# A change to a kernel

A Trainium2 kernel in Tile for eight cores. Each change is traced through the code before it is run; then its result is given, and at the end why.

## The inputs

From the reference program:

~~~python
kernel_name = 'mk_conv_attn_hybrid_d2_conv_nchw256_52d0c3'
~~~

The reference program's inputs, by name, type and shape, before any split over the cores:

~~~text
x: bfloat16 [1, 256, 48, 48]
L0_conv_Wq: bfloat16 [256, 256]
L0_conv_bq: bfloat16 [256]
L0_conv_Wk: bfloat16 [256, 256]
L0_conv_bk: bfloat16 [256]
L0_conv_Wv: bfloat16 [256, 256]
L0_conv_bv: bfloat16 [256]
L0_conv_Wo: bfloat16 [256, 256]
L0_conv_bo: bfloat16 [256]
L1_attn_W0: bfloat16 [256, 256]
L1_attn_b0: bfloat16 [256]
L1_attn_Ws: bfloat16 [256, 64]
L1_attn_bs: bfloat16 [64]
L1_attn_Wqkv: bfloat16 [256, 768]
L1_attn_bqkv: bfloat16 [768]
L1_attn_Wout: bfloat16 [256, 256]
L1_attn_bout: bfloat16 [256]
L1_ffn_Wg: bfloat16 [256, 8]
L1_ffn_bg: bfloat16 [8]
L1_ffn_W1: bfloat16 [8, 256, 1024]
L1_ffn_b1: bfloat16 [8, 1024]
L1_ffn_W2: bfloat16 [8, 1024, 256]
L1_ffn_b2: bfloat16 [8, 256]
~~~

## The kernel

This version passes the check below. Parts that the changes do not touch are left out, as marked.

~~~python
from contextlib import ExitStack
import concourse.bass as bass
import concourse.tile as tile
from concourse import mybir
from concourse.masks import make_identity
ACT = mybir.ActivationFunctionType
ALU = mybir.AluOpType
AX = mybir.AxisListType
F32 = mybir.dt.float32
BF = mybir.dt.bfloat16
I32 = mybir.dt.int32
U32 = mybir.dt.uint32
PSUM = bass.MemoryType.PSUM
GROUPS = [list(range(8))]
NPX = 2304
CAP = 128
LIMIT = 2.0 * (8.0 * 60.0) ** 2 / 1.05
T = 288
NQ = 1152
TT = 96
QT = 9
NSLOT = 81
SH = 256
XCH = ((0, 448, 288), (448, 704, 448), (1152, 704, 448), (1856, 448, 288))
def input_shard_spec():
    return {}
def kernel(tc, ins, outs):
    nc = tc.nc
    X = ins["x"].rearrange("a c h w -> (a c) (h w)")
    OUT = outs[0].rearrange("a c h w -> (a c) (h w)")
    w = {k: ins[k][:] for k in ins}
    def vec(name):
        return w[name].rearrange("(a n) -> a n", a=1)
    with tc.tile_pool(name="const", bufs=1) as cp, tc.tile_pool(name="work", bufs=1) as wk, tc.tile_pool(name="psT", bufs=1, space=PSUM) as pt:
        def pj(shape, dt=F32):
            return pt.tile(shape, dt, name="pj", tag="pj")
        dum = wk.tile([1, 2], F32, name="dum")
        nc.vector.memset(dum[:], 0.0)
        nc.scalar.activation(dum[:, 1:2], dum[:, 0:1], ACT.Exp)
        rows_e = cp.tile([6, 128], BF, name="rows_e")
        nc.scalar.dma_start(out=rows_e[0:2, :], in_=w["L0_conv_bk"].rearrange("(a n) -> a n", n=128))
        nc.scalar.dma_start(out=rows_e[2:6, :].rearrange("p (d n) -> p d n", d=2), in_=w["L0_conv_bq"].rearrange("(a b n) -> a b n", b=1, n=64).broadcast_to([4, 2, 64]))
        bvb = cp.tile([128, 256], BF, name="bvb")
        nc.scalar.dma_start(out=bvb[:], in_=vec("L0_conv_bv").broadcast_to([128, 256]))
        nhalf = cp.tile([128, 3, 1], F32, name="nhalf")
        nc.vector.memset(nhalf[:], -0.5)
        xs = cp.tile([128, 2, NPX], BF, name="xs")
        for off, n, a in XCH:
            nc.sync.dma_start(out=xs[:, :, off:off + n], in_=X[:, off:off + n].rearrange("(k p) n -> p k n", p=128))
        wz = cp.tile([128, 512], BF, name="wz")
        nc.vector.memset(wz[:], 0.0)
        idb = cp.tile([128, 128], BF, name="idb")
        make_identity(nc, idb[:])
        gm = cp.tile([128, 16, 8], F32, name="gm")
# ... lines 55 to 57 left out
        def load2(name, n, eng):
            t = cp.tile([128, 2, n], BF, name="ld_" + name)
            eng.dma_start(out=t[:], in_=w[name].rearrange("(k p) n -> p k n", p=128))
            return t
# ... lines 62 to 65 left out
        gmb = cp.tile([128, 128], F32, name="gmb")
        nc.gpsimd.tensor_scalar_mul(gmb[:], gm[:].rearrange("p a b -> p (a b)"), (NPX - n_act) / NPX)
        pid = nc.sync.partition_id()
        xo = cp.tile([128, 2, T], BF, name="xo")
        nc.sync.dma_start(out=xo[:], in_=X[:, bass.ds(pid * T, T)].rearrange("(k p) n -> p k n", p=128))
        xk = cp.tile([128, 2, SH], BF, name="xk")
        nc.sync.dma_start(out=xk[:], in_=X[:, bass.ds(pid * SH + SH, SH)].rearrange("(k p) n -> p k n", p=128))
        ones = cp.tile([128, 128], BF, name="ones")
        nc.gpsimd.memset(ones[:], 1.0)
        kvo = cp.tile([128, 2, 516], BF, name="kvo")
        kva = cp.tile([128, 18, 516], BF, name="kva")
        kvs, kvg = kva[:, 0:2], [kva[:, 2:10], kva[:, 10:18]]
        def vview(t, i):
            return t[:, i, 256:516].rearrange("p (h d) -> p h d", h=4)
# ... lines 80 to 88 left out
        rows = cp.tile([68, 128], BF, name="rows")
# ... lines 90 to 92 left out
        def loadrow(name, n):
            t = cp.tile([1, n], BF, name="row_" + name)
            nc.sync.dma_start(out=t[:], in_=vec(name))
            return t
        bob = cp.tile([TT, 256], BF, name="bob")
        nc.sync.dma_start(out=bob[:], in_=vec("L0_conv_bo").broadcast_to([TT, 256]))
        boutb = cp.tile([64, 256], BF, name="boutb")
        nc.sync.dma_start(out=boutb[:], in_=vec("L1_attn_bout").broadcast_to([64, 256]))
        xt = cp.tile([TT, 3, 256], F32, name="xt")
        xob = cp.tile([128, 2, T], F32, name="xob")
        bs_r = loadrow("L1_attn_bs", 64)
        bqkv_r = loadrow("L1_attn_bqkv", 768)
        bgb = cp.tile([TT, 8], BF, name="bgb")
        nc.sync.dma_start(out=bgb[:], in_=vec("L1_ffn_bg").broadcast_to([TT, 8]))
        b2n = cp.tile([8, 256], BF, name="b2n")
        nc.sync.dma_start(out=b2n[:], in_=w["L1_ffn_b2"])
        w1 = cp.tile([128, 8, 2, 1024], BF, name="w1")
        w2 = cp.tile([128, 8, 8, 256], BF, name="w2")
        junk = wk.tile([128, 512], BF, name="junk")
        stc = wk.tile([128, 4], F32, name="stc")
        aacc = [wk.tile([128, 2], F32, name="aacc%d" % c) for c in range(len(XCH) - 1)] + [stc[:, 2:4]]
        nblk = sum((n + 511) // 512 for _, n, _ in XCH)
        b0st = wk.tile([128, nblk, 6], F32, name="b0st")
        b1st = wk.tile([128, len(XCH), 6], F32, name="b1st")
        st1 = wk.tile([128, 2], F32, name="st1")
        xn = cp.tile([128, 2, 2 * SH + T], BF, name="xn")
        qd = cp.tile([128, QT, 4, 32], BF, name="qd")
        qdf = qd[:].rearrange("p t h n -> p (t h n)")
        wqT = cp.tile([128, 2, 4, 128], BF, name="wqT")
        wkT = cp.tile([128, 2, 256], BF, name="wkT")
        wvT = cp.tile([128, 2, 256], BF, name="wvT")
        woT = cp.tile([128, 2, 256], BF, name="woT")
        w0T = cp.tile([128, 2, 256], BF, name="w0T")
        cole = cp.tile([128, 6], F32, name="cole")
        cols = cp.tile([128, 64], F32, name="cols")
        b0c = cp.tile([128, 2], BF, name="b0c")
        boc = cp.tile([128, 2], F32, name="boc")
        wsr = cp.tile([128, 2, 64], BF, name="wsr")
        wsf = cp.tile([128, 2, 64], BF, name="wsf")
        wgf = cp.tile([128, 2, 8], BF, name="wgf")
        bws = cp.tile([1, 64], BF, name="bws")
        bwsb = cp.tile([TT, 64], F32, name="bwsb")
        wq2 = cp.tile([128, 2, 768], BF, name="wq2")
        bq2r = cp.tile([1, 768], BF, name="bq2r")
        woutm = cp.tile([128, 2, 4, 256], BF, name="woutm")
        mask4 = cp.tile([128, 4, 64], BF, name="mask4")
        osb = wk.tile([128, QT, 64], BF, name="osb")
        sel0 = cp.tile([8, 128], BF, name="sel0")
        iot = cp.tile([TT, 3, 8], F32, name="iot")
        cap = cp.tile([TT, CAP], BF, name="cap")
        ut = cp.tile([TT, TT], BF, name="ut")
        idw = cp.tile([TT, 3, TT + 8], BF, name="idw")
        idf = cp.tile([128, 128], F32, name="idf")
        engines = {mybir.EngineType.PE, mybir.EngineType.Activation, mybir.EngineType.DVE}
        po_ = tc.tile_pool(name="psO", bufs=1, space=PSUM, side="right")
        po = po_.__enter__()
        with tc.tile_pool(name="psA", bufs=2, space=PSUM) as pa, tc.tile_pool(name="pexp", bufs=7) as pe:
            def big(shape=(128, 2, 512), dt=F32):
                return pa.tile(list(shape), dt, name="s", tag="s")
            def warm(n, ps, rhs):
                for _ in range(n):
                    nc.tensor.matmul(ps[:, 0, 0:rhs.shape[-1]], wz[:, 0:128], rhs, start=True, stop=True)
            def transpose_w(dst, src, eng, ps):
                for co in range(2):
                    for ci in range(2):
                        nc.tensor.transpose(ps[:, ci, co * 128:(co + 1) * 128], src[:, co, ci * 128:(ci + 1) * 128], idb[:])
                eng(dst[:], ps[:])
            def proj_k(ps, off, co):
                for k in range(2):
                    nc.tensor.matmul(ps, wkT[:, k, co * 128:(co + 1) * 128], xn[:, k, off:off + SH], start=k == 0, stop=k == 1)
            def evac_k(dst, ps, co, eng):
                out, in_ = dst[:, :, co * 128:(co + 1) * 128], ps.rearrange("p (a n) -> p a n", a=2)
                if eng is nc.scalar:
                    nc.scalar.activation(out, in_, ACT.Identity, bias=cole[:, co:co + 1])
                else:
                    eng.tensor_scalar_add(out, in_, cole[:, co:co + 1])
            def proj_v(dst, ps, off):
                for i in range(2):
                    for k in range(2):
                        nc.tensor.matmul(ps[:, i * 256:(i + 1) * 256], xn[:, k, off + i * 128:off + (i + 1) * 128], wvT[:, k, :], start=k == 0, stop=k == 1)
                for i in range(2):
                    nc.vector.tensor_tensor(vview(dst, i)[:, :, 0:64], ps[:, i * 256:(i + 1) * 256].rearrange("p (h d) -> p h d", h=4), bvb[:].rearrange("p (h d) -> p h d", h=4), ALU.add)
# ... lines 175 to 189 left out
            def key_tile(i):
                return kva[:, i, :]
            ss = {}
            def ob(b, shape=(128, 512), dt=F32):
                return po.tile(list(shape), dt, name="o%d" % b, tag="o%d" % b)
            with tc.manual_schedule(engines=engines):
# ... lines 196 to 226 left out
                gs = wk.tile([128, 2, 2], F32, name="gs")
                ve = wk.tile([128, 2, 1], F32, name="gve")
                gr = wk.tile([128, 2, 1], F32, name="gr")
# ... lines 230 to 239 left out
                gm_ = wk.tile([128, 2, 1], F32, name="gnm")
# ... lines 241 to 298 left out
            def wo_T():
                wop = wk.tile([128, 2, 256], BF, name="wop")
                for co in range(2):
                    nc.vector.tensor_copy(wop[:, co, :].rearrange("p (m a d) -> p m a d", a=2, m=2), wo_n[:, co, :].rearrange("p (a m d) -> p m a d", a=2, m=2))
                ps = pj([128, 2, 256], BF)
                for co in range(2):
                    for m in range(2):
                        nc.tensor.transpose(ps[:, m, co * 128:(co + 1) * 128], wop[:, co, m * 128:(m + 1) * 128], idb[:])
                nc.vector.tensor_copy(woT[:], ps[:])
            ksq = xs[:].rearrange("p k n -> p (k n)").rearrange("p (i n) -> p i n", n=256)
            qsq = wk.tile([128, NQ], BF, name="qsq")
            halves = cp.tile([128, 2], BF, name="halves")
            flag = wk.tile([1, 1], I32, name="flag")
            nrm = wk.tile([128, 2], F32, name="nrm")
            nps = []
            def squares():
                nc.gpsimd.memset(halves[:], 0.0)
                for r in range(2):
                    nc.gpsimd.memset(halves[r * 64:(r + 1) * 64, r:r + 1], 1.0)
                nc.gpsimd.tensor_tensor(qsq[:], qdf, qdf, ALU.mult)
                nc.gpsimd.tensor_tensor(ksq[:, 0:2], kvs[:, :, 0:256], kvs[:, :, 0:256], ALU.mult)
                for a in range(2):
                    nc.gpsimd.tensor_tensor(ksq[:, 2 + 8 * a:10 + 8 * a], kvg[a][:, :, 0:256], kvg[a][:, :, 0:256], ALU.mult)
            def norms(part):
                if part == 0:
                    nps.append(pj([128, 128]))
                    for t in range(QT):
                        nc.tensor.matmul(nps[0][:, 72 + t:73 + t], qsq[:, t * 128:(t + 1) * 128], ones[:, 0:1], start=True, stop=True)
                for i in range(6 * part, 6 * part + 6):
                    for co in range(2):
                        nc.tensor.matmul(nps[0][:, 4 * i + 2 * co:4 * i + 2 * co + 2], ksq[:, i, co * 128:(co + 1) * 128], halves[:], start=True, stop=True)
                if part == 2:
                    nc.vector.tensor_reduce(nrm[:, 0:1], nps[0][:, 0:72], AX.X, ALU.max)
                    nc.vector.tensor_reduce(nrm[:, 1:2], nps[0][:, 72:81], AX.X, ALU.max)
            def bound():
                ps = pj([1, 2, 128])
                for c in range(2):
                    nc.tensor.matmul(ps[:, c, :], nrm[:, c:c + 1], idf[:], start=True, stop=True)
                m2 = wk.tile([1, 2, 1], F32, name="m2")
                nc.vector.tensor_reduce(m2[:], ps[:], AX.X, ALU.max)
                pr = wk.tile([1, 1], F32, name="pr")
                nc.vector.tensor_tensor(pr[:], m2[:, 0, :], m2[:, 1, :], ALU.mult)
                nc.vector.tensor_single_scalar(flag[:], pr[:], LIMIT, ALU.is_le)
            def fold_s():
                ps = pj([128, 2, 64])
                for c in range(2):
                    for k in range(2):
                        nc.tensor.matmul(ps[:, c, :], w0T[:, k, c * 128:(c + 1) * 128], ws_n[:, k, :], start=k == 0, stop=k == 1)
                nc.vector.tensor_copy(wsr[:], ps[:])
            def center(dst, src, n):
                ps = pj([128, 1, n])
                for k in range(2):
                    nc.tensor.matmul(ps[:, 0, :], ones[:], src[:, k, :], start=k == 0, stop=k == 1)
                nc.vector.scalar_tensor_tensor(dst[:], ps[:].broadcast_to([128, 2, n]), -1.0 / 256, src[:], ALU.mult, ALU.add)
            def fold_bs():
                ps = pj([1, 64])
                for k in range(2):
                    nc.tensor.matmul(ps[:], b0c[:, k:k + 1], ws_n[:, k, :], start=k == 0, stop=k == 1)
                nc.vector.tensor_tensor(bws[:], ps[:], bs_r[:], ALU.add)
                ps = pj([TT, 64])
                nc.tensor.matmul(ps[:], ones[0:1, 0:TT], bws[:], start=True, stop=True)
                nc.vector.tensor_copy(bwsb[:], ps[:])
            def fold_qkv(c, m):
                ps = pj([128, 384])
                for k in range(2):
                    nc.tensor.matmul(ps[:], w0T[:, k, c * 128:(c + 1) * 128], wqkv_n[:, k, m * 384:(m + 1) * 384], start=k == 0, stop=k == 1)
                nc.vector.tensor_copy(wq2[:, c, m * 384:(m + 1) * 384], ps[:])
            def fold_bq(m):
                ps = pj([1, 384])
                for k in range(2):
                    nc.tensor.matmul(ps[:], b0c[:, k:k + 1], wqkv_n[:, k, m * 384:(m + 1) * 384], start=k == 0, stop=k == 1)
                nc.vector.tensor_tensor(bq2r[:, m * 384:(m + 1) * 384], ps[:], bqkv_r[:, m * 384:(m + 1) * 384], ALU.add)
            def late_cols():
                ps = pj([128, 68], BF)
                nc.tensor.transpose(ps[:], rows[:], idb[:68, :68])
                nc.vector.tensor_copy(cols[:], ps[:, 0:64])
                nc.vector.tensor_copy(b0c[:], ps[:, 64:66])
                nc.vector.tensor_copy(boc[:], ps[:, 66:68])
                for c in range(2):
                    nc.gpsimd.tensor_scalar(xob[:, c, :], xo[:, c, :], boc[:, c:c + 1], None, ALU.add)
            def residual():
                ps = pj([TT, 3, 256], BF)
                for i in range(3):
                    for k in range(2):
                        nc.tensor.transpose(ps[:, i, k * 128:(k + 1) * 128], xo[:, k, i * TT:(i + 1) * TT], idb[:])
                for i in range(3):
                    nc.vector.tensor_tensor(xt[:, i, :], ps[:, i, :], bob[:], ALU.add)
            def late_const():
# ... lines 387 to 396 left out
                iot_i = cp.tile([TT, 8], I32, name="iot_i")
# ... lines 398 to 400 left out
                cap_i = cp.tile([TT, CAP], I32, name="cap_i")
# ... lines 402 to 415 left out
            with tc.manual_schedule(engines=engines):
                for n in range(NSLOT):
                    p = pe.tile([128, 2, 512], BF, name="p")
# ... lines 419 to 425 left out
            with tc.If(safe < 1):
                mx = wk.tile([128, QT, 1], F32, name="gmx")
                mt = wk.tile([128, QT, 1], F32, name="gmt")
                nc.vector.memset(mx[:], -3.0e38)
                kc = wk.tile([128, 1, 256], BF, name="kc")
# ... lines 431 to 439 left out
                nm = wk.tile([128, 2, 64], BF, name="nm")
# ... lines 441 to 445 left out
                nmt = wk.tile([128, 1, 128], BF, name="nmt")
                nc.vector.tensor_copy(nmt[:, 0, :], ps[:])
                pick = wk.tile([128, QT, 128], BF, name="pick")
# ... lines 449 to 455 left out
                kh = wk.tile([128, 1, 128], BF, name="kh")
                vh = wk.tile([128, 1, 130], BF, name="vh")
                with tc.For_i(0, 18, 1) as t:
                    with tc.For_i(0, 2, 1) as co:
                        nc.vector.tensor_copy(kh[:], kva[:, bass.ds(t, 1), bass.ds(co * 128, 128)])
                        nc.vector.tensor_copy(vh[:], kva[:, bass.ds(t, 1), bass.ds(co * 130 + 256, 130)])
                        for c in (0, 4, 8):
# ... lines 463 to 469 left out
                            p = pe.tile([128, 2, 512], BF, name="p")
# ... lines 471 to 476 left out
        with tc.tile_pool(name="psU", bufs=1, space=PSUM) as pu, tc.tile_pool(name="ffn", bufs=2) as fp, ExitStack() as late_pools:
            tk = [pu.tile([128, 512], F32, name="tk%d" % i, tag="tk%d" % i) for i in range(2)]
            accs = [pj([128, 512]), pu.tile([128, 512], F32, name="pu", tag="pu")]
            turns = {"m": 0, "h": 0}
            def pm(shape, dt=F32):
                return pb.tile(shape, dt, name="m", tag="m")
            def ph(shape, dt=F32):
                turns["p"] = turns.get("p", 0) + 1
                return (pu, pb)[turns["p"] % 2].tile(shape, dt, name="hp", tag="hp", bufs=1)
            def warm2(n, ps=None):
                if ps is None:
                    ps = ph([128, 256])[:]
                for _ in range(n):
                    nc.tensor.matmul(ps, wz[:, 0:128], wz[:, 0:256], start=True, stop=True)
            def ti(i):
                return tk[i // 2][0:TT, (i % 2) * 256:(i % 2) * 256 + 256]
            def tok(i):
                return slice(i * TT, (i + 1) * TT)
            def add_t(i, lhsT, rhs, stop=False):
                nc.tensor.matmul(ti(i), lhsT, rhs, start=False, stop=stop, skip_group_check=True)
            def add_c(c, lhsT, rhs, start=False):
                nc.tensor.matmul(accs[c][:, 0:T], lhsT, rhs, start=start, stop=False, skip_group_check=True)
            def stats(st, mv, r, split=False):
                def fin(i):
                    if split and i == 2:
                        nc.vector.tensor_tensor(r[:, i, :], mv[:, i, 0:1], mv[:, i, 0:1], ALU.mult)
                        nc.vector.scalar_tensor_tensor(r[:, i, :], mv[:, i, 1:2], 1e-5, r[:, i, :], ALU.add, ALU.subtract)
                    else:
                        nc.vector.bn_aggr(mv[:, i, :], st[:, i, :])
                        nc.vector.tensor_scalar_add(r[:, i, :], mv[:, i, 1:2], 1e-5)
                    nc.gpsimd.tensor_tensor(r[:, i, :], r[:, i, :], nhalf[0:TT, i, :], ALU.pow)
# ... lines 508 to 510 left out
                if split:
                    nc.scalar.activation(junk[0:TT, 0:256], ti(2), ACT.Copy, scale=1.0 / 256, accum_out=mv[:, 2, 0:1])
                    nc.scalar.activation(junk[0:TT, 0:256], ti(2), ACT.Square, scale=1.0 / 16, accum_out=mv[:, 2, 1:2])
                else:
                    nc.vector.bn_stats(st[:, 2, :], ti(2))
                fin(1)
                fin(2)
            def turn(dst, src, eng, i, pool):
                ps = pool([128, 2, TT], BF)
                for k in range(2):
                    nc.tensor.transpose(ps[:, k, :], src[:, i, k * 128:(k + 1) * 128], idb[:TT, :TT])
                return lambda: eng(dst[:, :, tok(i)], ps[:])
            vcopy, scopy = nc.vector.tensor_copy, nc.scalar.copy
            with tc.manual_schedule(engines=engines):
                for t, n in ((tk[0], 512), (tk[1], 256), (accs[0], T), (accs[1], T)):
                    nc.tensor.matmul(t[:, 0:n], wz[:, 0:128], wz[:, 0:n], start=True, stop=True, skip_group_check=True)
                warm2(6, pu.tile([128, 256], F32, name="hp", tag="hp", bufs=1)[:])
                rd = wk.tile([128, QT, 1], F32, name="rd")
                os_ = wk.tile([128, 7, 65], F32, name="os")
                f = "p a b -> p (a b)"
                o2 = o[2][:, 0:130].rearrange("p (j d) -> p j d", d=65)
                nc.scalar.copy(os_[:].rearrange(f), o[1][:, 0:455])
                scopy(tk[0][0:TT, :], xt[:, 0:2, :].rearrange("p a b -> p (a b)"))
                scopy(ti(2), xt[:, 2, :])
                for c in range(2):
                    scopy(accs[c][:, 0:T], xob[:, c, :])
                nc.vector.tensor_tensor(os_[:].rearrange(f), o[0][:, 0:455], os_[:].rearrange(f), ALU.add)
                nc.vector.reciprocal(rd[:, 0:7], os_[:, :, 64:65])
                nc.vector.reciprocal(rd[:, 7:9], o2[:, :, 64:65])
                nc.vector.tensor_tensor(osb[:, 0:7], os_[:, :, 0:64], rd[:, 0:7].broadcast_to([128, 7, 64]), ALU.mult)
                nc.vector.tensor_tensor(osb[:, 7:9], o2[:, :, 0:64], rd[:, 7:9].broadcast_to([128, 2, 64]), ALU.mult)
            po_.__exit__(None, None, None)
            pb = late_pools.enter_context(tc.tile_pool(name="psB", bufs=2, space=PSUM, side="right"))
            with tc.manual_schedule(engines=engines):
                oT = wk.tile([128, 2, QT, 32], BF, name="oT")
                for i in range(3):
                    ps = (pm, pm, ph)[i]([128, 3, 2, 32])
                    for t in range(3):
                        for a in range(2):
                            nc.tensor.matmul(ps[a * 64:(a + 1) * 64, t].rearrange("p m n -> p (m n)"), osb[:, 3 * i + t, :], idb[:, a * 64:(a + 1) * 64], start=True, stop=True)
                    (vcopy, scopy, vcopy)[i](oT[:, :, 3 * i:3 * i + 3, :].rearrange("p m t n -> p t m n"), ps[:])
                for i in range(3):
                    for k in range(2):
# ... lines 554 to 557 left out
                st1_ = wk.tile([TT, 3, 6], F32, name="ln1s")
                mv1 = wk.tile([TT, 3, 2], F32, name="ln1m")
                r1 = wk.tile([TT, 3, 1], F32, name="ln1r")
                stats(st1_, mv1, r1)
                x1 = wk.tile([TT, 3, 256], BF, name="x1")
                tT = wk.tile([128, 2, T], BF, name="tT")
                sl = wk.tile([TT, 3, 64], F32, name="sl")
                mx = wk.tile([TT, 3, 1], F32, name="mx")
                se = wk.tile([TT, 3, 64], BF, name="se")
                sm = wk.tile([TT, 3, 1], F32, name="sm")
                smr = wk.tile([TT, 3, 1], F32, name="smr")
                sw = wk.tile([TT, 3, 64], BF, name="sw")
                swr = wk.tile([TT, 3, 64], BF, name="swr")
                for c in range(2):
                    scopy(tT[:, c, :], accs[c][:, 0:T])
                warm2(3)
                ps = ph([TT, 3, 64])
                for i in range(3):
                    for c in range(2):
                        nc.tensor.matmul(ps[:, i, :], tT[:, c, tok(i)], wsf[:, c, :], start=c == 0, stop=c == 1)
                for i in range(3):
                    nc.scalar.activation(x1[:, i, :], ti(i), ACT.Identity, bias=mv1[:, i, 0:1], scale=-1.0)
                for i in range(3):
                    nc.vector.scalar_tensor_tensor(sl[:, i, :], ps[:, i, :], r1[:, i, :], bwsb[:], ALU.mult, ALU.add)
                    nc.vector.tensor_reduce(mx[:, i, :], sl[:, i, :], AX.X, ALU.max, negate=True)
                    nc.scalar.activation(se[:, i, :], sl[:, i, :], ACT.Exp, bias=mx[:, i, :], accum_out=sm[:, i, :])
                warm2(8)
                zp = pm([128, 3, 64])
                for i in range(3):
                    nc.vector.reciprocal(sm[:, i, :], sm[:, i, :])
                    nc.vector.scalar_tensor_tensor(smr[:, i, :], sm[:, i, :], -1.0, r1[:, i, :], ALU.mult, ALU.mult)
                    nc.vector.tensor_scalar(sw[:, i, :], se[:, i, :], sm[:, i, :], None, ALU.mult)
                    nc.vector.tensor_scalar(swr[:, i, :], se[:, i, :], smr[:, i, :], None, ALU.mult)
                    for c in (2, 0, 1):
                        lhsT = ones[0:TT, :] if c == 2 else x1[:, i, c * 128:(c + 1) * 128]
                        nc.tensor.matmul(zp[:, c, :], lhsT, (sw if c == 2 else swr)[:, i, :], start=i == 0 and c == 2, stop=i == 2 and c == 1, skip_group_check=True)
                    if i < 2:
                        warm2(1)
                zs = wk.tile([128, 192], BF, name="zs")
                vcopy(zs[:], zp[:].rearrange("p a b -> p (a b)"))
                zall = wk.tile([128, 8, 192], BF, name="zall")
                with tc.collective(replica_groups=GROUPS, shared_outs=[zall[:]], sems=1) as cc:
# ... lines 600 to 602 left out
                swT = wk.tile([64, T], BF, name="swT")
                ps = pm([64, T], BF)
                for i in range(3):
                    nc.tensor.transpose(ps[:, tok(i)], sw[:, i, :], idb[:TT, :TT])
                scopy(swT[:], ps[:])
                warm2(9)
                dsum, zsum = pm([128, 64]), pm([128, 2, 64])
                for r in range(8):
# ... lines 611 to 613 left out
                den = wk.tile([128, 64], F32, name="den")
                nc.vector.tensor_scalar_add(den[:], dsum[:], 1e-9)
                zb = wk.tile([128, 2, 64], BF, name="zb")
                scopy(zb[:], zsum[:])
                db = wk.tile([1, 64], BF, name="db")
                scopy(db[:], dsum[0:1, :])
                rden = wk.tile([128, 1, 64], F32, name="rden")
                nc.vector.reciprocal(rden[:, 0, :], den[:])
                mr = wk.tile([128, 4, 64], F32, name="mr")
                nc.vector.tensor_tensor(mr[:], mask4[:], rden[:].broadcast_to([128, 4, 64]), ALU.mult)
                warm2(2)
                def qkv(j, pool):
                    ps = pool([128, 2, 64])
                    for n in range(2):
                        m = slice((2 * j + n) * 128, (2 * j + n + 1) * 128)
                        for k in range(2):
                            nc.tensor.matmul(ps[:, n, :], wq2[:, k, m], zb[:, k, :], start=k == 0, stop=False)
                        nc.tensor.matmul(ps[:, n, :], bq2r[:, m], db[:], start=False, stop=True)
                    return ps
                qps_, kps, vps = qkv(0, ph), qkv(1, pm), qkv(2, pm)
                kT2 = wk.tile([128, 2, 64], BF, name="kT2")
                qm = wk.tile([128, 2, 4, 64], BF, name="qm")
# ... lines 636 to 643 left out
                vT = wk.tile([128, 2, 64], BF, name="vT")
                nc.vector.tensor_tensor(vT[:], vps[:], rden[:].broadcast_to([128, 2, 64]), ALU.mult)
                vw = wk.tile([128, 2, 2, 256], BF, name="vw")
# ... lines 647 to 653 left out
                smx = wk.tile([128, 4, 1], F32, name="smx")
                nc.vector.tensor_reduce(smx[:], sc[:], AX.X, ALU.max)
                sd = wk.tile([128, 4, 64], F32, name="sd")
# ... lines 657 to 661 left out
                sz = wk.tile([128, 4, 1], F32, name="sz")
                nc.vector.tensor_reduce(sz[:], sd[:], AX.X, ALU.add)
                nc.vector.reciprocal(sz[:], sz[:])
                sa = wk.tile([128, 4, 64], BF, name="sa")
                nc.vector.tensor_tensor(sa[:], sd[:], sz[:].broadcast_to([128, 4, 64]), ALU.mult)
                warm2(10)
                aT = wk.tile([128, 2, 128], BF, name="aT")
# ... lines 669 to 677 left out
                ms = wk.tile([64, 256], BF, name="ms")
# ... lines 679 to 684 left out
                st2_ = wk.tile([TT, 3, 6], F32, name="ln2s")
                mv2 = wk.tile([TT, 3, 2], F32, name="ln2m")
                r2 = wk.tile([TT, 3, 1], F32, name="ln2r")
# ... lines 688 to 696 left out
                x2 = wk.tile([TT, 3, 256], BF, name="x2")
                x2T = wk.tile([128, 2, T], BF, name="x2T")
                nmr = wk.tile([TT, 1], F32, name="nmr")
# ... lines 700 to 707 left out
                ev()
                warm2(3)
                ev = turn(x2T, x2, scopy, 2, ph)
                ev()
                warm2(3)
                lgs = wk.tile([TT, 3, 8], F32, name="lgs")
                t8 = wk.tile([TT, 3, 8], F32, name="t8")
                i8 = wk.tile([TT, 3, 8], U32, name="i8")
                for i in range(3):
                    nc.vector.scalar_tensor_tensor(lgs[:, i, :], lg[:, i, :], r2[:, i, :], bgb[:], ALU.mult, ALU.add)
                for i in range(3):
                    nc.vector.max(t8[:, i, :], lgs[:, i, :])
                for i in range(3):
                    nc.vector.max_index(i8[:, i, :], t8[:, i, :], lgs[:, i, :])
                i8f = wk.tile([TT, 3, 2], F32, name="i8f")
                vcopy(i8f[:], i8[:, :, 0:2])
                m12 = wk.tile([TT, 2, 3, 8], F32, name="m12")
                for c in range(2):
                    nc.vector.tensor_tensor(m12[:, c], iot[:], i8f[:, :, c:c + 1].broadcast_to([TT, 3, 8]), ALU.is_equal)
                mask = wk.tile([TT, 3, 8], BF, name="mask")
                nc.vector.tensor_tensor(mask[:], m12[:, 0], m12[:, 1], ALU.add)
                dlt = wk.tile([TT, 3, 1], F32, name="dlt")
                nc.vector.tensor_tensor(dlt[:], t8[:, :, 0:1], t8[:, :, 1:2], ALU.subtract)
                dm = wk.tile([TT, 3, 8], F32, name="dm")
                nc.vector.tensor_tensor(dm[:], m12[:, 0], m12[:, 1], ALU.subtract)
                up0 = {}
                def dense_up(t):
                    hp = cyc_h([128, T])
                    for k in range(2):
                        nc.tensor.matmul(hp[:], w1[:, 0, k, t * 128:(t + 1) * 128], x2T[:, k, :], start=k == 0, stop=k == 1)
                    up0[t] = fp.tile([128, T], BF, name="hf", bufs=8)
                    nc.scalar.activation(up0[t][:], hp[:], ACT.Gelu, bias=cols[:, t:t + 1])
                def cyc(tag, spare):
                    def f(shape, dt=F32):
                        turns[tag] += 1
                        if turns[tag] % 3 == 0:
                            return pu.tile(shape, dt, name=spare, tag=spare)
                        return (pm if tag == "m" else ph)(shape, dt)
                    return f
                cyc_m, cyc_h = cyc("m", "tk0"), cyc("h", "tk1")
                dense_up(0)
                dense_up(1)
                nc.scalar.activation(dlt[:], dlt[:], ACT.Tanh, scale=0.5)
                rk = cyc_m([TT, 4, 8])
                for i in range(3):
                    for j in range(i):
                        nc.tensor.matmul(rk[:, i, :], ones[0:TT, 0:TT], mask[:, j, :], start=j == 0, stop=False)
                    nc.tensor.matmul(rk[:, i, :], ut[:], mask[:, i, :], start=i == 0, stop=True)
                for i in range(3):
                    nc.tensor.matmul(rk[:, 3, :], ones[0:TT, 0:TT], mask[:, i, :], start=i == 0, stop=i == 2)
                s1 = wk.tile([TT, 3, 8], F32, name="s1")
                rkc = wk.tile([1, 7], F32, name="rkc")
                nc.vector.scalar_tensor_tensor(s1[:], rk[:, 0:3, :], 1.0, mask[:], ALU.add, ALU.mult)
                perms = {}
                vcopy(rkc[:], rk[0:1, 3, 1:8])
                cm = wk.tile([1, 1], F32, name="cm")
                fits = wk.tile([1, 1], I32, name="fits")
                def perm(s1e, shift=0.0, eng=nc.gpsimd):
                    pt_ = fp.tile([TT, 3, CAP], BF, name="perm", bufs=4)
                    for i in range(3):
                        if shift:
                            eng.tensor_scalar(pt_[:, i, :], cap[:], s1e[:, i, :], -shift, ALU.subtract, ALU.is_equal)
                        else:
                            eng.tensor_scalar(pt_[:, i, :], cap[:], s1e[:, i, :], None, ALU.is_equal)
                    return pt_
                def pick_in(pt_, eng):
                    ps = cyc_m([128, 2, CAP])
                    for k in range(2):
                        for i in range(3):
                            nc.tensor.matmul(ps[:, k, :], x2[:, i, k * 128:(k + 1) * 128], pt_[:, i, :], start=i == 0, stop=i == 2)
                    xg = fp.tile([128, 2, CAP], BF, name="xg")
                    return xg, lambda: eng(xg[:], ps[:])
                def spread_out(pt_, wcol):
                    ps = cyc_m([128, 3, TT + 8])
                    for i in range(3):
                        nc.tensor.matmul(ps[:, i, :], pt_[:, i, :], idw[:, i, :], start=True, stop=True)
                    g = fp.tile([128, 1], F32, name="g")
                    nc.vector.tensor_reduce(g[:], ps[:, :, TT + wcol], AX.X, ALU.add)
                    pw = fp.tile([128, 3, TT], BF, name="pw")
                    nc.vector.tensor_scalar(pw[:], ps[:, :, 0:TT], g[:], None, ALU.mult)
                    return pw
                def expert_up(xg, w1e, bcol):
                    hs = fp.tile([128, 8, CAP], BF, name="hs")
                    for t in range(8):
                        hp = cyc_h([128, CAP])
                        for k in range(2):
                            nc.tensor.matmul(hp[:], w1e[:, k, t * 128:(t + 1) * 128], xg[:, k, :], start=k == 0, stop=k == 1)
                        nc.scalar.activation(hs[:, t, :], hp[:], ACT.Gelu, bias=bcol[:, t:t + 1])
                    return hs
                def expert_down(hs, pw, w2e, last=False):
                    ps = cyc_m([128, 256])
                    for t in range(8):
                        nc.tensor.matmul(ps[:], hs[:, t, :], w2e[:, t, :], start=t == 0, stop=t == 7)
                    y = fp.tile([128, 256], BF, name="y")
                    if last:
                        vcopy(y[:, 0:128], ps[:, 0:128])
                        vcopy(y[:, 128:256], ps[:, 128:256])
                    else:
                        vcopy(y[:], ps[:])
                    for c in range(2):
                        add_c(c, y[:, c * 128:(c + 1) * 128], pw[:].rearrange("p i n -> p (i n)"))
                perms[1] = perm(s1[:, :, 1:2], eng=nc.vector)
                perms[2] = perm(s1[:, :, 2:3])
                for t in range(2, 5):
                    dense_up(t)
                g1 = wk.tile([TT, 3, 1], F32, name="g1")
                nc.vector.tensor_scalar(g1[:], dlt[:], 0.5, 0.5, ALU.mult, ALU.add)
                nc.vector.tensor_tensor(dm[:], dm[:], g1[:].broadcast_to([TT, 3, 8]), ALU.mult)
                nc.vector.tensor_tensor(idw[:, :, TT:TT + 8], dm[:], m12[:, 1], ALU.add)
                wdp = cyc_m([8, T], BF)
                for i in range(3):
                    nc.tensor.transpose(wdp[:, tok(i)], idw[:, i, TT:TT + 8], idb[:TT, :TT])
                wdT = wk.tile([8, T], BF, name="wdT")
                vcopy(wdT[:], wdp[:])
                dense_up(5)
                xg1, ev = pick_in(perms[1], vcopy)
                ps = cyc_m([128, T])
                nc.tensor.matmul(ps[:], sel0[:], wdT[:], start=True, stop=True)
                wb = wk.tile([128, T], BF, name="wb")
                vcopy(wb[:], ps[:])
                ev()
                xgs, pws = {1: xg1}, {}
                for t in range(6, 8):
                    dense_up(t)
                hws = []
                for t in range(8):
                    hw = fp.tile([128, T], BF, name="hw", bufs=8)
# ... lines 835 to 839 left out
                def up(e, t):
                    if t == 0:
                        hss[e] = fp.tile([128, 8, CAP], BF, name="hs")
                    hp = cyc_h([128, CAP])
                    for k in range(2):
                        nc.tensor.matmul(hp[:], w1[:, e, k, t * 128:(t + 1) * 128], xgs[e][:, k, :], start=k == 0, stop=k == 1)
                    nc.scalar.activation(hss[e][:, t, :], hp[:], ACT.Gelu, bias=cols[:, 8 * e + t:8 * e + t + 1])
                def down(e, ts):
                    for t in ts:
                        if t == 0:
                            dps[e] = cyc_m([128, 256])
                        nc.tensor.matmul(dps[e][:], hss[e][:, t, :], w2[:, e, t, :], start=t == 0, stop=t == 7)
                    if 7 in ts:
                        ys[e] = fp.tile([128, 256], BF, name="y")
                        if e < 7:
                            vcopy(ys[e][:], dps[e][:])
                        else:
                            vcopy(ys[e][:, 0:128], dps[e][:, 0:128])
                            vcopy(ys[e][:, 128:256], dps[e][:, 128:256])
                def out(e):
                    for c in range(2):
                        add_c(c, ys[e][:, c * 128:(c + 1) * 128], pws[e][:].rearrange("p i n -> p (i n)"))
                def pick(e, eng):
                    xgs[e], ev = pick_in(perms[e], eng)
                    ev()
                pick(2, vcopy)
                up(1, 0)
                up(1, 1)
# ... lines 868 to 874 left out
                pws[1] = spread_out(perms[1], 1)
                for e in range(3, 8):
                    perms[e] = perm(s1[:, :, e:e + 1])
                for e in range(1, 8):
                    fill = [lambda: down(e, (0, 1)), lambda: e > 1 and out(e - 1), lambda: down(e, (2, 3)), lambda: down(e, (4, 5)), lambda: down(e, (6, 7))]
                    for t in range(8):
                        if e < 7:
                            up(e + 1, t)
                        if t < 5:
                            fill[t]()
                        elif t == 5 and e < 6:
                            pick(e + 2, vcopy if e % 2 else scopy)
                        elif t == 6 and e < 7:
                            pws[e + 1] = spread_out(perms[e + 1], e + 1)
                out(7)
            fit = nc.values_load(fits[0:1, 0:1], min_val=0, max_val=1)
            with tc.If(fit < 1):
                kf = kva[:].rearrange("p i n -> p (i n)")
                w1e = kf[:, 0:2048].rearrange("p (a k n) -> p a k n", a=1, k=2)
                w2e = kf[:, 2048:4096].rearrange("p (a t n) -> p a t n", a=1, t=8)
                s1e = wk.tile([TT, 3, 1], F32, name="s1e")
                b1e = wk.tile([128, 1, 8], F32, name="b1e")
                with tc.For_i(1, 8, 1) as e:
                    nc.gpsimd.tensor_copy(w1e, w1[:, bass.ds(e, 1)])
                    nc.vector.tensor_copy(w2e, w2[:, bass.ds(e, 1)])
                    nc.vector.tensor_copy(s1e[:], s1[:, :, bass.ds(e, 1)])
                    nc.vector.tensor_copy(b1e[:], cols[:].rearrange("p (e t) -> p e t", t=8)[:, bass.ds(e, 1), :])
                    nc.vector.tensor_copy(idw[:, :, TT:TT + 1], idw[:, :, TT:TT + 8][:, :, bass.ds(e, 1)])
                    for p in range(1, (T + CAP - 1) // CAP):
                        pt_ = perm(s1e, float(p * CAP))
                        xg, ev = pick_in(pt_, vcopy)
                        ev()
                        expert_down(expert_up(xg, w1e[:, 0], b1e[:, 0]), spread_out(pt_, 0), w2e[:, 0])
            fo = wk.tile([128, 2, T], BF, name="fo")
            vcopy(fo[:, 0, :], accs[0][:, 0:T])
            scopy(fo[:, 1, :], accs[1][:, 0:T])
            fall = xs[:].rearrange("p k n -> p (k n)").rearrange("p (c r n) -> p c r n", r=8, c=2)
            with tc.collective(replica_groups=GROUPS, shared_outs=[fall[:, 0], fall[:, 1]], sems=2) as cc:
# ... lines 913 to 918 left out
~~~

## The check

Each version is built for the chip and then run in the instruction-level simulator with its race detector on. The run must end, and the outputs must be finite and agree with the reference within bounds. A version can fail by a data race, a semaphore race, a deadlock, NaN or inf, wrong values, a read of memory that it has not written, or a refusal by the build. The simulator fills memory that was never written with NaN and refuses most reads of bytes that still belong to an earlier tile. Tile gives a tile its slot at its first write; tiles of one tag take their slots in the order in which the code first writes them, while other ready work may be reordered; a deadlock over slots is found when the kernel is built. The race detector takes semaphore waits and drains, with what follows from them, as order. Queue order serves between TensorE's matmuls and transposes, except in the row-tile case below; on another engine it does not order a compute instruction's write after an earlier compute instruction's read, whatever the distance. It also counts as data races, when nothing orders them, two engines on one PSUM bank and 32-partition quadrant, reads included; two matmuls from different row tiles of one tiling mode into one bank and quadrant; and two Pool instructions in which different Q7 cores both read or both write the same 16 partitions, the cores being counted from each operand's start partition. A wait on an engine's compute instruction covers its earlier compute instructions. Most reads of SBUF or PSUM bytes last written under another tensor's name are refused, padding included.

## Change 1, to the kernel above

~~~diff
--- before.py
+++ after.py
@@ -534,11 +534,11 @@
                 scopy(ti(2), xt[:, 2, :])
                 for c in range(2):
                     scopy(accs[c][:, 0:T], xob[:, c, :])
+                nc.vector.reciprocal(rd[:, 7:9], o2[:, :, 64:65])
+                nc.vector.tensor_tensor(osb[:, 7:9], o2[:, :, 0:64], rd[:, 7:9].broadcast_to([128, 2, 64]), ALU.mult)
                 nc.vector.tensor_tensor(os_[:].rearrange(f), o[0][:, 0:455], os_[:].rearrange(f), ALU.add)
                 nc.vector.reciprocal(rd[:, 0:7], os_[:, :, 64:65])
-                nc.vector.reciprocal(rd[:, 7:9], o2[:, :, 64:65])
                 nc.vector.tensor_tensor(osb[:, 0:7], os_[:, :, 0:64], rd[:, 0:7].broadcast_to([128, 7, 64]), ALU.mult)
-                nc.vector.tensor_tensor(osb[:, 7:9], o2[:, :, 0:64], rd[:, 7:9].broadcast_to([128, 2, 64]), ALU.mult)
             po_.__exit__(None, None, None)
             pb = late_pools.enter_context(tc.tile_pool(name="psB", bufs=2, space=PSUM, side="right"))
             with tc.manual_schedule(engines=engines):
@@ -581,7 +581,7 @@
                     nc.vector.scalar_tensor_tensor(sl[:, i, :], ps[:, i, :], r1[:, i, :], bwsb[:], ALU.mult, ALU.add)
                     nc.vector.tensor_reduce(mx[:, i, :], sl[:, i, :], AX.X, ALU.max, negate=True)
                     nc.scalar.activation(se[:, i, :], sl[:, i, :], ACT.Exp, bias=mx[:, i, :], accum_out=sm[:, i, :])
-                warm2(8)
+                warm2(15)
                 zp = pm([128, 3, 64])
                 for i in range(3):
                     nc.vector.reciprocal(sm[:, i, :], sm[:, i, :])
@@ -730,6 +730,11 @@
                 nc.vector.tensor_tensor(dlt[:], t8[:, :, 0:1], t8[:, :, 1:2], ALU.subtract)
                 dm = wk.tile([TT, 3, 8], F32, name="dm")
                 nc.vector.tensor_tensor(dm[:], m12[:, 0], m12[:, 1], ALU.subtract)
+                nc.scalar.activation(dlt[:], dlt[:], ACT.Tanh, scale=0.5)
+                g1 = wk.tile([TT, 3, 1], F32, name="g1")
+                nc.vector.tensor_scalar(g1[:], dlt[:], 0.5, 0.5, ALU.mult, ALU.add)
+                nc.vector.tensor_tensor(dm[:], dm[:], g1[:].broadcast_to([TT, 3, 8]), ALU.mult)
+                nc.vector.tensor_tensor(idw[:, :, TT:TT + 8], dm[:], m12[:, 1], ALU.add)
                 up0 = {}
                 def dense_up(t):
                     hp = cyc_h([128, T])
@@ -747,7 +752,6 @@
                 cyc_m, cyc_h = cyc("m", "tk0"), cyc("h", "tk1")
                 dense_up(0)
                 dense_up(1)
-                nc.scalar.activation(dlt[:], dlt[:], ACT.Tanh, scale=0.5)
                 rk = cyc_m([TT, 4, 8])
                 for i in range(3):
                     for j in range(i):
@@ -777,15 +781,17 @@
                             nc.tensor.matmul(ps[:, k, :], x2[:, i, k * 128:(k + 1) * 128], pt_[:, i, :], start=i == 0, stop=i == 2)
                     xg = fp.tile([128, 2, CAP], BF, name="xg")
                     return xg, lambda: eng(xg[:], ps[:])
-                def spread_out(pt_, wcol):
+                def spread_of(pt_, wcol, name="pw"):
                     ps = cyc_m([128, 3, TT + 8])
                     for i in range(3):
                         nc.tensor.matmul(ps[:, i, :], pt_[:, i, :], idw[:, i, :], start=True, stop=True)
                     g = fp.tile([128, 1], F32, name="g")
                     nc.vector.tensor_reduce(g[:], ps[:, :, TT + wcol], AX.X, ALU.add)
-                    pw = fp.tile([128, 3, TT], BF, name="pw")
+                    pw = fp.tile([128, 3, TT], BF, name=name)
                     nc.vector.tensor_scalar(pw[:], ps[:, :, 0:TT], g[:], None, ALU.mult)
                     return pw
+                def spread_out(e):
+                    pws[e] = spread_of(perms[e], e)
                 def expert_up(xg, w1e, bcol):
                     hs = fp.tile([128, 8, CAP], BF, name="hs")
                     for t in range(8):
@@ -794,40 +800,31 @@
                             nc.tensor.matmul(hp[:], w1e[:, k, t * 128:(t + 1) * 128], xg[:, k, :], start=k == 0, stop=k == 1)
                         nc.scalar.activation(hs[:, t, :], hp[:], ACT.Gelu, bias=bcol[:, t:t + 1])
                     return hs
-                def expert_down(hs, pw, w2e, last=False):
+                def expert_down(hs, pw, w2e):
                     ps = cyc_m([128, 256])
                     for t in range(8):
                         nc.tensor.matmul(ps[:], hs[:, t, :], w2e[:, t, :], start=t == 0, stop=t == 7)
-                    y = fp.tile([128, 256], BF, name="y")
-                    if last:
-                        vcopy(y[:, 0:128], ps[:, 0:128])
-                        vcopy(y[:, 128:256], ps[:, 128:256])
-                    else:
-                        vcopy(y[:], ps[:])
+                    y = fp.tile([128, 256], BF, name="yo")
+                    vcopy(y[:], ps[:])
                     for c in range(2):
                         add_c(c, y[:, c * 128:(c + 1) * 128], pw[:].rearrange("p i n -> p (i n)"))
                 perms[1] = perm(s1[:, :, 1:2], eng=nc.vector)
                 perms[2] = perm(s1[:, :, 2:3])
-                for t in range(2, 5):
-                    dense_up(t)
-                g1 = wk.tile([TT, 3, 1], F32, name="g1")
-                nc.vector.tensor_scalar(g1[:], dlt[:], 0.5, 0.5, ALU.mult, ALU.add)
-                nc.vector.tensor_tensor(dm[:], dm[:], g1[:].broadcast_to([TT, 3, 8]), ALU.mult)
-                nc.vector.tensor_tensor(idw[:, :, TT:TT + 8], dm[:], m12[:, 1], ALU.add)
                 wdp = cyc_m([8, T], BF)
                 for i in range(3):
                     nc.tensor.transpose(wdp[:, tok(i)], idw[:, i, TT:TT + 8], idb[:TT, :TT])
                 wdT = wk.tile([8, T], BF, name="wdT")
                 vcopy(wdT[:], wdp[:])
-                dense_up(5)
+                dense_up(2)
+                dense_up(3)
                 xg1, ev = pick_in(perms[1], vcopy)
                 ps = cyc_m([128, T])
                 nc.tensor.matmul(ps[:], sel0[:], wdT[:], start=True, stop=True)
                 wb = wk.tile([128, T], BF, name="wb")
+                ev()
                 vcopy(wb[:], ps[:])
-                ev()
                 xgs, pws = {1: xg1}, {}
-                for t in range(6, 8):
+                for t in range(4, 8):
                     dense_up(t)
                 hws = []
                 for t in range(8):
@@ -872,21 +869,20 @@
                         add_c(c, w2[:, 0, t, c * 128:(c + 1) * 128], hws[t][:])
                     if t < 6:
                         up(1, t + 2)
-                pws[1] = spread_out(perms[1], 1)
+                spread_out(1)
                 for e in range(3, 8):
                     perms[e] = perm(s1[:, :, e:e + 1])
                 for e in range(1, 8):
-                    fill = [lambda: down(e, (0, 1)), lambda: e > 1 and out(e - 1), lambda: down(e, (2, 3)), lambda: down(e, (4, 5)), lambda: down(e, (6, 7))]
+                    fill = [lambda: down(e, (0, 1)), lambda: e < 6 and pick(e + 2, vcopy if e % 2 else scopy), lambda: down(e, (2, 3)), lambda: down(e, (4, 5)), lambda: down(e, (6, 7))]
                     for t in range(8):
                         if e < 7:
                             up(e + 1, t)
                         if t < 5:
                             fill[t]()
-                        elif t == 5 and e < 6:
-                            pick(e + 2, vcopy if e % 2 else scopy)
-                        elif t == 6 and e < 7:
-                            pws[e + 1] = spread_out(perms[e + 1], e + 1)
-                out(7)
+                        elif t == 5 and e < 7:
+                            spread_out(e + 1)
+                        elif t == 6 and e > 1:
+                            out(e - 1)
             fit = nc.values_load(fits[0:1, 0:1], min_val=0, max_val=1)
             with tc.If(fit < 1):
                 kf = kva[:].rearrange("p i n -> p (i n)")
@@ -904,7 +900,8 @@
                         pt_ = perm(s1e, float(p * CAP))
                         xg, ev = pick_in(pt_, vcopy)
                         ev()
-                        expert_down(expert_up(xg, w1e[:, 0], b1e[:, 0]), spread_out(pt_, 0), w2e[:, 0])
+                        expert_down(expert_up(xg, w1e[:, 0], b1e[:, 0]), spread_of(pt_, 0, "pwo"), w2e[:, 0])
+            out(7)
             fo = wk.tile([128, 2, T], BF, name="fo")
             vcopy(fo[:, 0, :], accs[0][:, 0:T])
             scopy(fo[:, 1, :], accs[1][:, 0:T])
~~~

### Trace

1. Hunks in diff order.
 - Epilogue of attention: the two `o2` operations (`rd[:, 7:9]`, `osb[:, 7:9]`) move ahead of the `os_` sum on DVE. Touches banks o0, o1, o2.
 - `warm2(8)` becomes `warm2(15)`: one `hp` tile.
 - Tanh on `dlt`, then `g1`, `dm` and `idw[:, :, TT:TT + 8]`, move ahead of `dense_up(0)`; the old places are deleted.
 - `spread_out` splits into `spread_of(pt_, wcol, name)` and `spread_out(e)`; `expert_down` loses `last` and uses tag `yo`.
 - The `dense_up(2..7)` calls are redistributed; `ev()` moves before `vcopy(wb...)`.
 - In the expert loop, `pick` moves to t=1, `spread_out` to t=5, `out(e - 1)` to t=6.
 - The fallback uses `pwo`; `out(7)` moves after the `If`. Tags: pw, y, xg, perm, m, tk0, hp, tk1.

2. Epilogue. `nc.vector.reciprocal(rd[:, 7:9], o2[:, :, 64:65])` reads PSUM o2 into SBUF, then a tensor_tensor reads o2 as its only PSUM input. ACT meanwhile reads o1 and writes tk0, tk1 and the accs, which are separate live tiles with their own banks. The `os_` sum has one PSUM input (o0) and the SBUF `os_`, written earlier by `nc.scalar.copy`. Columns 0:7 and 7:9 of `rd` and `osb` are disjoint, and all nine columns are written before the `po_` pool closes. No DVE instruction now waits on anything issued later. Closed.

3. `warm2(15)` calls `ph` once, as `warm2(8)` did, so the pu/pb alternation is unchanged. The live logits `ps` took the preceding `ph` turn and sits in the other pool. The extra matmuls are queued on PE into one tile, each with start and stop. Closed.

4. Gate hunk. `dlt` is written by the DVE subtract and `dm` by the next DVE line; both precede `nc.scalar.activation(dlt[:], dlt[:], ACT.Tanh, scale=0.5)`. Then g1 = 0.5*tanh+0.5, dm = (m1-m2)*g1, idw = dm+m2: with gate g this gives g on the first expert and 1-g on the second, the same formula as before. Does any printed line between the old and new places read the old `dm` or `dlt`? `mask` uses only `m12`; `s1` uses `rk` and `mask`. None does. Can ACT and DVE wait on each other here? Tanh waits on earlier DVE work and g1 waits on Tanh; the earlier ACT work is the x2T copies. No cycle. The in-place `dm` update has the same form as the old line. The identity columns of `idw` are not printed (late_const).

5. `dense_up` turns. h counts 1, 2 for t=0, 1, then 3 (tk1) for t=2, after `wdp`. tk1 held ti(2), whose token work precedes x2T. m counts: rk 1, wdp 2, pick_in(1) 3 (tk0), the wb `ps` 4, pick(2) 5, spread(1) 6 (tk0). These are the old turns. `wdp` transposes read the new `idw`, written before by DVE. `ev()` reads turn 3 and `vcopy(wb...)` turn 4; both matmul groups precede both copies, so the swap changes only DVE order. `hf` has 8 buffers for t=0..7. Closed.

6. Expert loop indices. e=1: down(1) pieces, pick(3) at t=1, spread_out(2) at t=5, no out. e=2: pick(4), spread_out(3), out(1). e=4: pick(6), spread_out(5), out(3). e=5: pick(7). e=6: no pick, spread_out(7), out(5). e=7: t=5 fails `e < 7`, t=6 gives out(6). out(7) follows later. Every expert is added exactly once. The lambdas run inside their own iteration, so they see the right `e`.

7. m slots. Per e up to 5 the turns are down, pick, spread: three turns, three buffers. The `dps[e]` buffer is held from t=0 to t=4; pick at t=1 and spread at t=5 use the other two turns, and each buffer is freed by an earlier DVE or ACT read. Accumulating groups in separate buffers cannot clear each other's bits.

8. xg, two buffers: pick(3) at e=1 takes the buffer of xgs[1], last read by up(1, 7) before the loop. pick(4) at e=2 takes xgs[2]'s, last read by up(2, 7) at e=1. pick(7) at e=5 takes xgs[5]'s, read last at e=4. y, two buffers: ys[3] is written at e=3, t=4 and needs ys[1], read by out(1) at e=2, t=6. ys[7] needs ys[5], read at e=6, t=6. Both are earlier.

9. pw, two buffers: pws[1] and pws[2] occupy them. At e=2, t=5, DVE `nc.vector.tensor_scalar(pw[:], ...)` writes pws[3], while pws[1] is still to be read by out(1) at t=6, later in the code. Is this a slot deadlock? DVE stops at that write until PE has run out(1). PE's path to it is the three spread matmuls, up(3, 6), then `add_c`. up(3, 6) reads xgs[3], copied at e=1, and an hp buffer freed by an ACT Gelu. out(1) reads ys[1] (DVE, e=1, t=4) and pws[1] (before the loop). None needs a DVE instruction after the blocked one. ACT's Gelus need only hp results and an hs buffer already released by down(1). So DVE waits on PE, and PE does not wait back.

10. The same at e=6: pws[7] waits on out(5), whose ys[5] and pws[5] are complete. up(7, 6) uses xgs[7], copied at e=5. No cycle. It remains open whether the scheduler accepts a release that comes later in code. The perm tag gives a sample: perms[6] takes the buffer of perms[2], whose last reader is spread_out(2) inside the later loop. That write is on Pool, outside `engines`, so the sample is not an exact match. For DVE the argument is the acyclic graph of step 9.

11. perm, four buffers, with the new places: perms[7] waits on spread_out(3) at e=2, t=5; pick(7) is at e=5, t=1. perms[6] waits on spread_out(2) at e=1, and pick(6) is at e=4. Both precede their need.

12. Fallback and `out(7)`. ys[7] and pws[7] now stay live across the `If`. Inside, `y` became `yo` and `pw` became `pwo`, so the loop does not contend for buffers holding live tiles. xg, hs and perm there reuse tiles whose readers are done before the `If`. `For_i ... as e` rebinds the outer `e`, but `out` takes its own argument 7. The fallback rewrites `idw[:, :, TT:TT + 1]` after pws[7] was formed. `out(7)` adds with start=False into the same accs; fallback contributions add in either order, and `vcopy(fo...)`/`scopy(fo...)` read the accs later through tracked dependences. The Trainium skill says a matmul without `first_mm` accumulates where the bit is set; the opening matmuls set the bits and no later start=True goes to those banks. Growth: pwo 2×576 plus yo 2×512 bytes, about 2.1 KiB, small.

13. Weighing. All moved reads have their writers ahead of them, engines and operands are legal, and no certain fault was met. The riskiest access is the pws[3] write at e=2, t=5, which needs out(1) from t=6; it is closed by `add_c` reading only ys[1] and pws[1], both finished earlier on DVE. A stricter scheduler would turn that into a build deadlock. Forecast: the version passes, with deadlock as the main alternative.

Verdict before the run: it passes the check (chance of passing: 77 in 100).

### Result

The version passed the check.

## Why change 1 passed

A near version deadlocked:

~~~text
concourse.bass_interp.DeadlockException: Deadlock detected!
Tile pw_3414 (needed by I-3342, BassTileConditionalBlock from kernel.py::891) is waiting for a slot of tag 'pw' (without tag= or offset=, a tile's tag is its name) of pool 'ffn' (bufs=2); only 1 of that tag's slots is held (by pw_3301), but this control-flow block can't start until as many are free as its body uses.
If the tiles on a line above must be live at the same time, raise bufs= for their tag or give some of them another tag.
Core 0, ins I-3496, InstMatmult from kernel.py::498 deadlocked waiting for instruction I-3494, InstMatmult from kernel.py::498 to start in instruction I-3496
[cut]
~~~

From that version to this one:

~~~diff
--- before.py
+++ after.py
@@ -782,5 +782,5 @@
                     xg = fp.tile([128, 2, CAP], BF, name="xg")
                     return xg, lambda: eng(xg[:], ps[:])
-                def spread_of(pt_, wcol):
+                def spread_of(pt_, wcol, name="pw"):
                     ps = cyc_m([128, 3, TT + 8])
                     for i in range(3):
@@ -788,5 +788,5 @@
                     g = fp.tile([128, 1], F32, name="g")
                     nc.vector.tensor_reduce(g[:], ps[:, :, TT + wcol], AX.X, ALU.add)
-                    pw = fp.tile([128, 3, TT], BF, name="pw")
+                    pw = fp.tile([128, 3, TT], BF, name=name)
                     nc.vector.tensor_scalar(pw[:], ps[:, :, 0:TT], g[:], None, ALU.mult)
                     return pw
@@ -801,14 +801,10 @@
                         nc.scalar.activation(hs[:, t, :], hp[:], ACT.Gelu, bias=bcol[:, t:t + 1])
                     return hs
-                def expert_down(hs, pw, w2e, last=False):
+                def expert_down(hs, pw, w2e):
                     ps = cyc_m([128, 256])
                     for t in range(8):
                         nc.tensor.matmul(ps[:], hs[:, t, :], w2e[:, t, :], start=t == 0, stop=t == 7)
-                    y = fp.tile([128, 256], BF, name="y")
-                    if last:
-                        vcopy(y[:, 0:128], ps[:, 0:128])
-                        vcopy(y[:, 128:256], ps[:, 128:256])
-                    else:
-                        vcopy(y[:], ps[:])
+                    y = fp.tile([128, 256], BF, name="yo")
+                    vcopy(y[:], ps[:])
                     for c in range(2):
                         add_c(c, y[:, c * 128:(c + 1) * 128], pw[:].rearrange("p i n -> p (i n)"))
@@ -905,5 +901,5 @@
                         xg, ev = pick_in(pt_, vcopy)
                         ev()
-                        expert_down(expert_up(xg, w1e[:, 0], b1e[:, 0]), spread_of(pt_, 0), w2e[:, 0])
+                        expert_down(expert_up(xg, w1e[:, 0], b1e[:, 0]), spread_of(pt_, 0, "pwo"), w2e[:, 0])
             out(7)
             fo = wk.tile([128, 2, T], BF, name="fo")
~~~

The change moves `out(7)` behind `with tc.If(fit < 1):`, so `ys[7]` and `pws[7]` stay live across that block. The place that could most easily have broken is the tag use inside it. Tags 'pw' and 'y' have `bufs=2` in pool `ffn`. In the near version the fallback body still called `spread_of(pt_, 0)`, which allocates under 'pw', and `expert_down` allocated under 'y'.

Its message gives the rule: the control-flow block "can't start until as many are free as its body uses". It reports one 'pw' slot held, by `pw_3301`; by the code this is `pws[7]`, the only 'pw' tile written before the block and still to be read after it. Its reader `out(7)` stands after the block and adds into the same accs as its body, while the block waits for both slots to be free: a cycle. The waiting instruction I-3342 is a `BassTileConditionalBlock`.

Here the body uses `spread_of(pt_, 0, "pwo")` and `name="yo"`, so it asks nothing of 'pw' or 'y', and the tiles held for `out(7)` do not block it. The fallback's other `fp` tags, `perm`, `xg`, `hs` and `g`, have all their earlier readers in code before the `If`. Dropping the `last` branch plays no part in the cycle. That 'y' would have blocked the block in the same way is not run on its own; the message names only 'pw'.

On a chip. No chip run of this version is shown, and a pass in the simulator leaves that open.

The trace in hindsight. The deciding step is 12: "`y` became `yo` and `pw` became `pwo`, so the loop does not contend for buffers holding live tiles". It did not state the block-level rule that all slots the body's own tiles take must be free at its start.



The pass settles step 10's open doubt: the `pws[3]` write at t=5 ahead of `out(1)` at t=6 builds.

To carry over. When a tile's last reader is moved behind a Tile `If`, check every tag the body allocates: a tag shared with the tile left live can keep the block from starting, so the body needs its own tag or enough buffers.
